# A change to a kernel

A Trainium2 kernel in raw Bass. Each change is traced through the code before it is run; then its result is given, and at the end why.

## The inputs

From the reference program:

~~~python
kernel_name = 'mk_seq_postln_d1_jaxref_r4_f06ab0'
_drawn_inputs = setup_inputs
def setup_inputs(seed: int=0):
    np.random.seed(seed)
    _w = jnp.asarray
    def _L0_attn_setup():
        import jax, jax.numpy as jnp
        import numpy as np
        D_MODEL = 256
        D_STATE = 128
        BATCH = 16
        SEQ = 512
        LN_EPS = 1e-05
        key = jax.random.key(seed)
        ks = jax.random.split(key, 4)
        x = jax.random.normal(ks[0], (BATCH, SEQ, D_MODEL), dtype=jnp.float32)
        A = jax.random.normal(ks[1], (D_STATE, D_STATE), dtype=jnp.float32) * 0.01
        B = jax.random.normal(ks[2], (D_STATE, D_MODEL), dtype=jnp.float32) * 0.01
        C = jax.random.normal(ks[3], (D_MODEL, D_STATE), dtype=jnp.float32) * 0.01
        D = jnp.ones((D_MODEL,), dtype=jnp.float32)
        gamma = jnp.ones((D_MODEL,), dtype=jnp.float32)
        beta = jnp.zeros((D_MODEL,), dtype=jnp.float32)
        return {'x': x, 'A': A, 'B': B, 'C': C, 'D': D, 'gamma': gamma, 'beta': beta}
    _L0_attn_in = _L0_attn_setup()
    def _L0_ffn_setup():
        import jax, jax.numpy as jnp
        import numpy as np
        B, S, H = (2, 1024, 256)
        I = 128
        E = 8
        TOPK = 2
        NGROUP = 2
        TOPK_GROUP = 1
        ROUTED_SCALE = 1.0
        def _silu(x):
            return x * jax.nn.sigmoid(x)
        key = jax.random.key(seed)
        ks = jax.random.split(key, 9)
        def w(k, shape, s=0.05):
            return jax.random.normal(k, shape, dtype=jnp.float32) * s
        return {'hidden_states': jax.random.normal(ks[0], (B, S, H), dtype=jnp.float32), 'router_weight': w(ks[1], (E, H)), 'correction_bias': w(ks[2], (E,)), 'w_gate': w(ks[3], (E, H, I)), 'w_up': w(ks[4], (E, H, I)), 'w_down': w(ks[5], (E, I, H)), 'sw_gate': w(ks[6], (H, I)), 'sw_up': w(ks[7], (H, I)), 'sw_down': w(ks[8], (I, H))}
    _L0_ffn_in = _L0_ffn_setup()
    _d = {'L0_attn_x': _L0_attn_in['x'], 'L0_attn_A': _L0_attn_in['A'], 'L0_attn_B': _L0_attn_in['B'], 'L0_attn_C': _L0_attn_in['C'], 'L0_attn_D': _L0_attn_in['D'], 'L0_attn_gamma': _L0_attn_in['gamma'], 'L0_attn_beta': _L0_attn_in['beta'], 'L0_ffn_router_weight': _L0_ffn_in['router_weight'], 'L0_ffn_correction_bias': _L0_ffn_in['correction_bias'], 'L0_ffn_w_gate': _L0_ffn_in['w_gate'], 'L0_ffn_w_up': _L0_ffn_in['w_up'], 'L0_ffn_w_down': _L0_ffn_in['w_down'], 'L0_ffn_sw_gate': _L0_ffn_in['sw_gate'], 'L0_ffn_sw_up': _L0_ffn_in['sw_up'], 'L0_ffn_sw_down': _L0_ffn_in['sw_down']}
    _x0 = _d['L0_attn_x']
    _d['L0_attn_x'] = jax.random.normal(jax.random.fold_in(jax.random.key(seed), 1), (2, 2048, 256), dtype=_x0.dtype)
    del _x0
    return _d
def setup_inputs(seed=0):
    import zlib
    import numpy as np
    out = dict(_drawn_inputs(seed))
    spreads = {'L0_attn_D': (1.0, 0.2), 'L0_attn_gamma': (1.0, 0.2), 'L0_attn_beta': (0.0, 0.1)}
    factors = {'L0_attn_A': 8.0, 'L0_attn_B': 6.224, 'L0_attn_C': 5.965}
    for name, (base, spread) in spreads.items():
        noise = np.random.default_rng([zlib.crc32(name.encode()), seed]).standard_normal(out[name].shape)
        drawn = base * np.exp(spread * noise) if base else spread * noise
        out[name] = jnp.asarray(drawn.astype(out[name].dtype))
    for name, factor in factors.items():
        out[name] = (out[name] * factor).astype(out[name].dtype)
    return out
~~~

## The kernel

This version passes the check below. Parts that the changes do not touch are left out, as marked.

~~~python
from contextlib import ExitStack
import concourse.bass as bass
from concourse import mybir
ALU = mybir.AluOpType
ACT = mybir.ActivationFunctionType
F32 = mybir.dt.float32
F16 = mybir.dt.float16
I32 = mybir.dt.int32
AX_X = mybir.AxisListType.X
RMAX = bass.bass_isa.ReduceOp.max
P = 128
LN_EPS = 1e-5
MET = 2.0 ** -20
def ssm_moe_kernel(nc, x, A, B, C, D, gamma, beta, router_weight, correction_bias,
                   w_gate, w_up, w_down, sw_gate, sw_up, sw_down, comb_dram, out):
    NB, S, DM = x.shape
    NS = A.shape[0]
    E, _, I = w_gate.shape
    KT = DM // P
    L = NB * S // P
    NCH = P // NB
    WARM = 4
    T4 = 4
    G = L // T4
    GT = T4 * P
    E1 = E + 1
    EPG = E // 2
    assert NS == P and I == P and DM == 2 * P and L % (2 * T4) == 0
    XS = 2.0 ** 11
    WTOP = 14
    with ExitStack() as ctx:
        def sb(name, shape, dt=F32):
            return ctx.enter_context(nc.sbuf_tensor(name, shape, dt))
        def sem(name):
            return ctx.enter_context(nc.semaphore(name))
# ... lines 36 to 38 left out
        states = sb("states", [P, L, P])
# ... lines 40 to 51 left out
        AT = sb("AT", [P, NS])
        BT = sb("BT", [P, KT, NS])
        CT = sb("CT", [P, KT, P])
# ... lines 55 to 79 left out
        comb_all = late[:, 7 * GT:(7 + E) * GT].rearrange("p (e t) -> p e t", e=E)
        x2 = wg[:, :, :, :].rearrange("p e k i -> p (e k i)")[:, 0:2 * T4 * DM].rearrange("p (a t d) -> p a t d", a=2, t=T4)
        y1 = wu[:, :, :, :].rearrange("p e k i -> p (e k i)")[:, 0:T4 * DM].rearrange("p (t d) -> p t d", t=T4)
        z2 = wd[:, :, :].rearrange("p e d -> p (e d)")[:, 0:T4 * DM].rearrange("p (t d) -> p t d", t=T4)
        st = sb("st", [P, 3, T4, 6])
        mv = sb("mv", [P, 3, T4, 2])
# ... lines 86 to 88 left out
        eps = sb("eps", [P, T4])
        x2T = sb("x2T", [P, 2, 2, KT, GT], F16)
        th = sb("th", [P, T4, E])
        score = sb("score", [P, T4, E])
        choice = sb("choice", [P, T4, E])
        more, both = sb("more", [P, T4, E // 2]), sb("both", [P, T4, E // 2])
        top, across, mask, total = (sb(n, [P, T4, 2]) for n in ("top", "across", "mask", "total"))
        ahead, level = sb("ahead", [P, T4, E, E]), sb("level", [P, T4, E, E])
        lower = sb("lower", [P, E, E])
        rank, kept = sb("rank", [P, T4, E]), sb("kept", [P, T4, E])
        h16 = sb("h16", [P, 3, 2, GT], F16)
        comb = sb("comb", [P, T4, E])
        combT = sb("combT", [E, GT])
        bank = [ctx.enter_context(nc.psum_tensor(f"bank{i}", [P, 512], F32)) for i in range(8)]
        ps_scan = bank[4:6]
        ps_xT, ps_mats = bank[0:4], bank[6:8]
        ps_g, ps_u, ps_y = bank[0:2], bank[2:4], bank[4:6]
        ps_comb, ps_misc = bank[6], bank[7]
        x_in = [sem(f"x_in{i}") for i in range(L // T4)]
        x_rest = sem("x_rest")
        AB_in, Cr_in, D_in, vecs_in = sem("AB_in"), sem("Cr_in"), sem("D_in"), sem("vecs_in")
        w_in = [sem(f"w_in{i}") for i in range(3)]
        const_step, consts = sem("const_step"), sem("consts")
        AB_turned, AB_done, Cr_turned, Cr_done = sem("AB_turned"), sem("AB_done"), sem("Cr_turned"), sem("Cr_done")
        xT_turned, xT_first, xT_done = sem("xT_turned"), sem("xT_first"), sem("xT_done")
        seed_clear, scan_mm, scan_tanh = sem("seed_clear"), sem("scan_mm"), sem("scan_tanh")
        met_step, met_part, met_all, met_known = sem("met_step"), sem("met_part"), sem("met_all"), sem("met_known")
        fb_mm, fb_tanh, fb_kept = sem("fb_mm"), sem("fb_tanh"), sem("fb_kept")
        skip_done, res_done = sem("skip_done"), sem("res_done")
        wmax_part, wmax_known, wstep, weights_ready = sem("wmax_part"), sem("wmax_known"), sem("wstep"), sem("weights_ready")
        w_high = [sem(f"w_high{i}") for i in range(5)]
        def ahead_sems(prefix):
            names = ("c_done y1_done st1_done mv1_done scaled1 z1_done st2_done mv2_done x2_ready "
                     "rstd1_ready rstd2_ready x2_turned x2_high x2_low logits_done th_done choice_step route_step").split()
            return {name: sem(prefix + name) for name in names}
        main, again = ahead_sems(""), ahead_sems("again_")
        again_up, again_rstd_step = sem("again_up"), sem("again_rstd_step")
        states_high, states_low, rstd_step, rstd3_ready = sem("states_high"), sem("states_low"), sem("rstd_step"), sem("rstd3_ready")
# ... lines 127 to 135 left out
        out_dram = out.rearrange("b s d -> (b s) d").rearrange("(p l) d -> p l d", l=L)
        chunks = [L // T4 - 1] + list(range(L // T4 - 1))
        pairs = [c * T4 // 2 + j for c in chunks for j in range(T4 // 2)]
        WEIGHT_LOADS = [
            (w_gate.rearrange("e (k p) i -> p (e k) i", p=P), wg[:, 1:E1, :, :].rearrange("p e k i -> p (e k) i"),
             sw_gate.rearrange("(k p) i -> p k i", p=P), wg[:, 0, :, :]),
            (w_up.rearrange("e (k p) i -> p (e k) i", p=P), wu[:, 1:E1, :, :].rearrange("p e k i -> p (e k) i"),
             sw_up.rearrange("(k p) i -> p k i", p=P), wu[:, 0, :, :]),
            (w_down.rearrange("e i d -> i e d"), wd[:, 1:E1, :], sw_down, wd[:, 0, :])]
        NVEC = 3
        FIRST = 2
        HALVES = 2 * (len(pairs) - FIRST)
        PE_AT = {1: (0, 0), 2: (0, 1), 4: (1, 0), 5: (1, 1), 16: (4, 0), 17: (4, 1), 20: (5, 0), 21: (5, 1),
                 24: (6, 0), 25: (6, 1)}
        ACT_AT = {18: 5, 22: 6, 26: 7}
        UP_FROM = 26
        WHOLE = 2
        NUP = 2 * 3 * KT
        CHOICE_STEPS, STEPS = 10, 6
        block = ctx.enter_context(nc.Block())
        @block.sync
        def _(sp):
            def load_x(n):
                parts = [(0, 2, x_in[chunks[n]]), (2, 4, x_rest)] if n == 0 else [(0, 4, x_in[chunks[n]])]
                for t0, t1, arrived in parts:
                    part = slice(chunks[n] * T4 + t0, chunks[n] * T4 + t1)
                    sp.dma_start(xres[:, part, :], x_dram[:, part, :]).then_inc(arrived, 16)
            def load_weights(i):
                routed, to_routed, shared, to_shared = WEIGHT_LOADS[i]
                sp.dma_start(to_routed, routed).then_inc(w_in[i], 16)
                sp.dma_start(to_shared, shared).then_inc(w_in[i], 16)
# ... lines 167 to 185 left out
            def send(tile, count):
                sp.wait_ge(out_ready, tile + count)
                sp.dma_start(out_dram[:, bass.ds(tile, count), :], xskip[:, bass.ds(tile, count), :]).then_inc(out_sent, 16)
            def spread_comb(g):
                sp.wait_ge(combT_ready, g + 1)
                there = comb_dram[:, bass.ds(g * GT, GT)]
                sp.dma_start(there, combT[:, :]).then_inc(comb_written, 16)
                sp.wait_ge(comb_written, (g + 1) * 16)
                for e in range(E):
                    if not isinstance(g, int):
                        sp.wait_ge(h_done, (g - 1) * E + (e + 1))
                    sp.dma_start(comb_all[:, e, :], comb_dram[e, bass.ds(g * GT, GT)].partition_broadcast(P)
                                 ).then_inc(comb_in[e], 16)
# ... lines 199 to 206 left out
        def _(pe):
# ... lines 208 to 210 left out
            for k in range(KT):
                last = pe.transpose(ps_mats[0][:, (k + 1) * P:(k + 2) * P], B_sb[:, k * P:(k + 1) * P], ident[:, :])
            last.then_inc(AB_turned, 1)
            def turn_Cr():
                pe.wait_ge(Cr_in, 16 * 2)
                for k in range(KT):
                    pe.transpose(ps_mats[1][:, k * P:(k + 1) * P], C_sb[:, k, :], ident[:, :])
                for k in range(KT):
                    last = pe.transpose(ps_mats[1][:, KT * P + k * E:KT * P + (k + 1) * E], rw_sb[:, k * P:(k + 1) * P],
                                        ident[0:E, 0:E])
                last.then_inc(Cr_turned, 1)
            def turn_x(n, k):
                pair = pairs[n]
                pe.wait_ge(x_rest if n == 1 else x_in[pair * 2 // T4], 16)
                for j in range(2):
                    last = pe.transpose(ps_xT[(2 * n + k) % 4][:, j * P:(j + 1) * P],
                                        xres[:, pair * 2 + j, k * P:(k + 1) * P], ident[:, :])
                last.then_inc(xT_turned, 1)
            def drive(s, tile):
                if s % 2 == 0 and s < 2 * FIRST:
                    pe.wait_ge(xT_first, s + 2)
                elif s % 2 == 0 and s < L:
                    pe.wait_ge(xT_done, s - 2 * FIRST + 2)
                for k in range(KT):
                    pe.matmul(ps_scan[s % 2][:, 0:P], BT[:, k, :], xT[:, k, tile, :], start=(k == 0), stop=False)
            def scan_step(s, tiles, before):
                if s:
                    pe.wait_ge(scan_tanh, s)
                pe.matmul(ps_scan[s % 2][:, 0:P], AT[:, :], before, start=False, stop=True).then_inc(scan_mm, 1)
                if s + 1 < len(tiles):
                    drive(s + 1, tiles[s + 1])
# ... lines 242 to 249 left out
            for s in range(WARM + L):
# ... lines 251 to 253 left out
                if s == WARM:
                    turn_Cr()
            def piece(e, g, par, sems, halves=(0, 1)):
                for half in halves:
                    if e in (0, 1):
                        if half == 0 and e == 1:
                            pe.wait_ge(sems["y1_done"], g * 2 + 1)
                        elif half == 0 and (not isinstance(g, int) or g):
                            pe.wait_ge(sems["th_done"], g)
                        elif half == 0:
                            pe.wait_ge(Cr_done, 2)
                        dst = ps_misc[:, half * DM:(half + 1) * DM]
                        t = 2 * e + half
                        if isinstance(g, int) and g < WHOLE:
                            last = pe.matmul(dst, states[:, g * T4 + t, :], CT[:, :, :].rearrange("p k d -> p (k d)"),
                                             start=True, stop=True)
                        else:
                            pe.wait_ge(states_low, g - WHOLE + 1)
                            for m, (ps, pc) in enumerate(((0, 0), (0, 1), (1, 0))):
                                last = pe.matmul(dst, states16[:, ps, t, :], C16[:, pc, :, :].rearrange("p k d -> p (k d)"),
                                                 start=(m == 0), stop=(m == 2))
                        last.then_inc(sems["c_done"], 1)
                    elif e in (4, 5):
                        if half == 0 and e == 4:
                            pe.wait_ge(sems["x2_ready"], g * T4 + 2)
                        elif half == 0:
                            pe.wait_ge(sems["x2_low"], g * 2 + 1)
                        for j in range(2):
                            pe.transpose(ps_misc[:, (half * 2 + j) * P:(half * 2 + j + 1) * P],
                                         x2[:, par, 2 * (e - 4) + j, half * P:(half + 1) * P],
                                         ident[:, :]).then_inc(sems["x2_turned"], 1)
                    elif e == 6:
                        if half == 0:
                            pe.wait_ge(sems["x2_low"], g * 2 + 2)
                        for t in (2 * half, 2 * half + 1):
                            n = 0
                            for px, pw in ((0, 0), (0, 1), (1, 0)):
                                for k in range(KT):
                                    last = pe.matmul(ps_misc[:, t * E:(t + 1) * E], x2T[:, par, px, k, t * P:(t + 1) * P],
                                                     rw16[:, pw, k, :], start=(n == 0), stop=(n == 3 * KT - 1))
                                    n += 1
                            last.then_inc(sems["logits_done"], 1)
            def up_products(e, par, b, of=range(NUP)):
                for n in of:
                    ps, w = ((ps_g[b], wg16), (ps_u[b], wu16))[n // (NUP // 2)]
                    m = n % (NUP // 2)
                    pw, px = ((0, 0), (0, 1), (1, 0))[m % 3]
                    last = pe.matmul(ps[:, :], w[:, pw, e, m // 3, :], x2T[:, par, px, m // 3, :],
                                     start=(m == 0), stop=(m == NUP // 2 - 1))
                return last
            def up(g, e, par, b):
                n = g * E1 + e
                if not isinstance(n, int) or n >= 2:
                    pe.wait_ge(gu_done, n - 1)
                if e == 0:
                    pe.wait_ge(main["x2_low"], g * 2 + 2)
                up_products(e, par, b).then_inc(up_done, 1)
            def early_up(n):
                last = up_products(n // NUP, 0, n // NUP, of=(n % NUP,))
                if n % NUP == NUP - 1:
                    last.then_inc(up_done, 1)
            n_up = 0
            for i in range(L):
                s = WARM + L + i
                scan_step(s, tiles, seeds if i == 0 else states[:, i - 1, :])
                if i in PE_AT:
                    e, half = PE_AT[i]
                    piece(e, 0, 0, main, halves=(half,))
                if i == UP_FROM:
                    pe.wait_ge(weights_ready, 5)
                if i >= UP_FROM:
                    for n in (n_up, n_up + 1):
                        early_up(n)
                    n_up += 2
            for n in range(n_up, 2 * NUP):
                early_up(n)
            pe.wait_ge(met_known, 1)
            runs_met = pe.value_load(met[0:1, 0:1], min_val=0, max_val=1)
            with pe.If(runs_met == 0):
                with pe.Fori(0, NCH) as c:
                    with pe.Fori(0, L // 2) as l:
                        for j in range(2):
                            for k in range(KT):
                                pe.matmul(ps_scan[j][:, 0:NB], BT[:, k, :],
                                                 xT[:, k, l * 2 + j, :].rearrange("p (b c) -> p c b", b=NB)[:, c, :],
                                                 start=(k == 0), stop=False)
                            pe.wait_ge(fb_tanh, c * L + l * 2 + (j + 1))
                            pe.matmul(ps_scan[j][:, 0:NB], AT[:, :], fb_state[:, 1 - j, :],
                                      start=False, stop=True).then_inc(fb_mm, 1)
                pe.wait_ge(fb_kept, NCH * L)
                for e in range(E1):
                    piece(e, 0, 0, again)
                for e in range(2):
                    up_products(e, 0, e).then_inc(again_up, 1)
                pe.wait_ge(again["route_step"], STEPS)
            def turn_comb(g):
                pe.wait_ge(main["route_step"], (g + 1) * STEPS)
                if not isinstance(g, int) or g:
                    pe.wait_ge(combT_ready, g)
                for t in range(T4):
                    last = pe.transpose(ps_comb[0:E, t * P:(t + 1) * P], comb[:, t, :], ident[:, :])
                last.then_inc(comb_turned, 1)
            def down_product(e, t, m, start=False):
                ph, pw = ((0, 0), (0, 1), (1, 0))[m]
                return pe.matmul(ps_y[t // 2][:, (t % 2) * DM:(t % 2 + 1) * DM],
                                 h16[:, e % 3, ph, t * P:(t + 1) * P], wd16[:, pw, e, :],
                                 start=start, stop=(e == E1 - 1 and m == 2), skip_group_check=True)
            def down(g, e):
                pe.wait_ge(h_low, g * E1 + (e + 1))
                if e == 0 and (not isinstance(g, int) or g):
                    pe.wait_ge(z2_done, 2 * g)
                for t in range(T4):
                    for m in range(3):
                        last = down_product(e, t, m, start=(e == 0 and t % 2 == 0 and m == 0))
                last.then_inc(down_done, 1)
            def group(g, par, first=False, final=False):
                for e in range(E1):
                    b = (par + e) % 2
                    if e < E1 - 1:
                        if e or not first:
                            up(g, e + 1, par, 1 - b)
                    elif not final:
                        up(g + 1, 0, 1 - par, 1 - b)
                        turn_comb(g + 1)
                    if e:
                        down(g, e - 1)
                    elif not first:
                        down(g - 1, E1 - 1)
                    if not final:
                        piece(e, g + 1, 1 - par, main)
            turn_comb(0)
            group(0, 0, first=True)
            group(1, 1)
            with pe.Fori(1, G // 2 - 1) as two:
                group(two * 2, 0)
                group(two * 2 + 1, 1)
            group(G - 2, 0)
            group(G - 1, 1, final=True)
            pe.wait_ge(h_high, G * E1)
            for t in range(T4):
                for m in range(2):
                    down_product(E1 - 1, t, m)
            pe.wait_ge(h_low, G * E1)
            for t in range(T4):
                down_product(E1 - 1, t, 2).then_inc(last_down, 1)
        @block.scalar
        def _(act):
            def piece(e, g, par, sems):
                if e in (5, 6):
                    half = e - 5
                    act.wait_ge(sems["x2_turned"], g * 8 + 4 * (half + 1))
                    nc.scalar.activation(
                        x2T[:, par, 0, :, half * 2 * P:(half + 1) * 2 * P],
                        ps_misc[:, :].rearrange("p (k t) -> p k t", k=KT), ACT.Copy, scale=XS).then_inc(sems["x2_high"], 1)
                elif e == 7:
                    act.wait_ge(sems["logits_done"], (g + 1) * T4)
                    if not isinstance(g, int) or g:
                        act.wait_ge(sems["choice_step"], g * CHOICE_STEPS)
                    nc.scalar.activation(th[:, :, :], ps_misc[:, 0:T4 * E].rearrange("p (t e) -> p t e", t=T4),
                                         ACT.Tanh, scale=l_un[:, 0:1]).then_inc(sems["th_done"], 1)
            act.wait_ge(seed_clear, 1)
            nc.scalar.activation(act_warm[:, :], seed[:, 0, 0:1], ACT.Silu)
            def step(s, dst):
                act.wait_ge(scan_mm, s + 1)
                nc.scalar.activation(dst, ps_scan[s % 2][:, 0:P], ACT.Tanh).then_inc(scan_tanh, 1)
            for s in range(WARM + L):
                if s in (WARM - 1, WARM + L - 1):
# ... lines 421 to 449 left out
            def silu(g, e, b):
                n = g * E1 + e
                act.wait_ge(up_done, n + 1)
                if not isinstance(n, int) or n >= 2:
                    act.wait_ge(gu_done, n - 1)
                nc.scalar.activation(sg[:, b, :], ps_g[b][:, :], ACT.Silu, scale=g_un[:, 0:1]).then_inc(silu_done, 1)
            def high(g, e, b):
                n = g * E1 + e
                if e:
                    act.wait_ge(h_done, g * E + e)
                else:
                    act.wait_ge(gu_done, n + 1)
                if not isinstance(n, int) or n >= 3:
                    act.wait_ge(down_done, n - 2)
                nc.scalar.activation(h16[:, e % 3, 0, :], h[:, b, :], ACT.Copy).then_inc(h_high, 1)
            def copy_comb(g):
                act.wait_ge(comb_turned, g + 1)
                if not isinstance(g, int) or g:
                    act.wait_ge(comb_written, g * 16)
                nc.scalar.activation(combT[:, :], ps_comb[0:E, 0:GT], ACT.Copy).then_inc(combT_ready, 1)
            def group(g, par, first=False, final=False):
                for e in range(E1):
                    silu(g, e, (par + e) % 2)
                    if e == 0 and first:
                        copy_comb(0)
                    if e == 0 and not first and not final:
                        act.wait_ge(main["c_done"], (g + 1) * T4)
                        nc.scalar.activation(states16[:, 0, :, :], states[:, bass.ds((g + 1) * T4, T4), :],
                                             ACT.Copy, scale=XS).then_inc(states_high, 1)
                    if e == 7 and not final:
                        piece(e, g + 1, 1 - par, main)
                    elif e == 8 and not final:
                        copy_comb(g + 1)
                    high(g, e, (par + e) % 2)
                    if e < 7 and not final:
                        piece(e, g + 1, 1 - par, main)
# ... lines 486 to 493 left out
        def _(dve):
# ... lines 495 to 497 left out
            nc.vector.tensor_copy(AT[:, :], ps_mats[0][:, 0:P])
            nc.vector.tensor_copy(BT[:, :, :].rearrange("p k n -> p (k n)"), ps_mats[0][:, P:(KT + 1) * P]).then_inc(AB_done, 1)
            UN = 2.0 ** -WTOP / XS
            HS = 2.0 ** 15 / (DM * DM * 4)
            WEIGHTS = [
# ... lines 503 to 507 left out
            def greatest(i):
                nc.vector.tensor_reduce(wmax[:, i:i + 1], WEIGHTS[i][1], AX_X, ALU.max,
                                        apply_absolute_value=True).then_inc(wmax_part, 1)
            def scales():
                dve.wait_ge(wmax_known, 1)
# ... lines 513 to 527 left out
            def split(i):
                _, flat, parts = WEIGHTS[i]
                nc.vector.tensor_scalar(parts[:, 0, :], flat, wscale[:, i:i + 1], None, ALU.mult).then_inc(w_high[i], 1)
                dve.wait_ge(w_high[i], 1)
                nc.vector.scalar_tensor_tensor(parts[:, 1, :], flat, wscale[:, i:i + 1], parts[:, 0, :],
                                               ALU.mult, ALU.subtract).then_inc(weights_ready, 1)
            for n in range(FIRST):
                for k in range(KT):
                    dve.wait_ge(xT_turned, 2 * n + k + 1)
                    nc.vector.tensor_copy(xT[:, k, pairs[n] * 2:pairs[n] * 2 + 2, :].rearrange("p j c -> p (j c)"),
                                          ps_xT[2 * n + k][:, 0:2 * P]).then_inc(xT_first, 1)
            dve.wait_ge(Cr_turned, 1)
            nc.vector.tensor_copy(rwT[:, :, :].rearrange("p k n -> p (k n)"),
                                  ps_mats[1][:, KT * P:KT * P + KT * E]).then_inc(Cr_done, 1)
            nc.vector.tensor_copy(CT[:, :, :].rearrange("p k n -> p (k n)"),
                                  ps_mats[1][:, 0:KT * P]).then_inc(Cr_done, 1)
            dve.wait_ge(Cr_done, 2)
            greatest(2)
            greatest(4)
            for i in (0, 1, 3):
                dve.wait_ge(w_in[min(i, 2)], 16 * 2)
                greatest(i)
            scales()
            for i in (0, 1, 3, 2):
                split(i)
            def stats(k, g, src, st_sem, mv_sem, t0, t1):
                for t in range(t0, t1):
                    nc.vector.bn_stats(st[:, k, t, :], src(t)).then_inc(st_sem, 1)
                dve.wait_ge(st_sem, g * T4 + t1)
                nc.vector.memset(carrier[:, :], 0.0)
                for t in range(t0, t1):
                    nc.vector.bn_aggr(mv[:, k, t, :], st[:, k, t, :]).then_inc(mv_sem, 1)
            def piece(e, g, par, sems):
                if e in (1, 2):
                    e -= 1
                    dve.wait_ge(sems["c_done"], g * T4 + 2 * (e + 1))
                    dst, sums = y1[:, 2 * e:2 * e + 2, :], ps_misc[:, :].rearrange("p (j d) -> p j d", j=2)
                    skip = xskip[:, bass.ds(g * T4 + 2 * e, 2), :]
                    if isinstance(g, int) and g < WHOLE:
                        nc.vector.tensor_tensor(dst, sums, skip, ALU.add).then_inc(sems["y1_done"], 1)
                    else:
                        nc.vector.scalar_tensor_tensor(dst, sums, c_un[:, 0:1], skip, ALU.mult, ALU.add
                                                       ).then_inc(sems["y1_done"], 1)
                    dve.wait_ge(sems["y1_done"], g * 2 + (e + 1))
                    stats(0, g, lambda t: y1[:, t, :], sems["st1_done"], sems["mv1_done"], 2 * e, 2 * e + 2)
                    dve.wait_ge(sems["mv1_done"], g * T4 + 2 * (e + 1))
                    for t in (2 * e, 2 * e + 1):
                        nc.vector.scalar_tensor_tensor(y1[:, t, :], y1[:, t, :], mv[:, 0, t, 0:1], gamma_bc[:, :],
                                                       ALU.subtract, ALU.mult).then_inc(sems["scaled1"], 1)
                elif e == 3:
                    dve.wait_ge(sems["rstd1_ready"], g + 1)
                    for t in range(T4):
                        dve.wait_ge(sems["scaled1"], g * T4 + (t + 1))
                        nc.vector.scalar_tensor_tensor(y1[:, t, :], y1[:, t, :], rstd[:, 0, 1, t:t + 1],
                                                       xres[:, g * T4 + t, :], ALU.mult, ALU.add).then_inc(sems["z1_done"], 1)
                    dve.wait_ge(sems["z1_done"], (g + 1) * T4)
                    stats(1, g, lambda t: y1[:, t, :], sems["st2_done"], sems["mv2_done"], 0, T4)
                elif e == 4:
                    dve.wait_ge(sems["rstd2_ready"], g + 1)
                    dve.wait_ge(sems["mv2_done"], (g + 1) * T4)
                    for t in range(T4):
                        nc.vector.tensor_scalar(x2[:, par, t, :], y1[:, t, :], mv[:, 1, t, 0:1],
                                                rstd[:, 1, 1, t:t + 1], ALU.subtract, ALU.mult).then_inc(sems["x2_ready"], 1)
                elif e in (5, 6):
                    half = e - 5
                    dve.wait_ge(sems["x2_high"], g * 2 + half + 1)
                    nc.vector.scalar_tensor_tensor(
                        x2T[:, par, 1, :, half * 2 * P:(half + 1) * 2 * P],
                        ps_misc[:, :].rearrange("p (k t) -> p k t", k=KT), XS,
                        x2T[:, par, 0, :, half * 2 * P:(half + 1) * 2 * P], ALU.mult, ALU.subtract).then_inc(sems["x2_low"], 1)
            tt, ts = nc.vector.tensor_tensor, nc.vector.tensor_scalar
            def choose(g, sems):
                done = 0
                def then(ins):
                    nonlocal done
                    done += 1
                    ins.then_inc(sems["choice_step"], 1)
                    dve.wait_ge(sems["choice_step"], g * CHOICE_STEPS + done)
                dve.wait_ge(sems["th_done"], g + 1)
                then(ts(score[:, :, :], th[:, :, :], 0.5, 0.5, ALU.mult, ALU.add))
                then(tt(choice[:, :, :], score[:, :, :], cbias_bc[:, :].unsqueeze(1).to_broadcast([P, T4, E]), ALU.add))
                by2 = choice[:, :, :].rearrange("p t (q a) -> p t q a", a=2)
                tt(more[:, :, :], by2[:, :, :, 0], by2[:, :, :, 1], ALU.max)
                then(tt(both[:, :, :], by2[:, :, :, 0], by2[:, :, :, 1], ALU.add))
                more2 = more[:, :, :].rearrange("p t (q a) -> p t q a", a=2)
                both2 = both[:, :, :].rearrange("p t (q a) -> p t q a", a=2)
                tt(top[:, :, :], both2[:, :, :, 0], both2[:, :, :, 1], ALU.max)
                then(tt(across[:, :, :], more2[:, :, :, 0], more2[:, :, :, 1], ALU.add))
                then(tt(top[:, :, :], top[:, :, :], across[:, :, :], ALU.max))
                tt(mask[:, :, 0:1], top[:, :, 0:1], top[:, :, 1:2], ALU.is_ge)
                then(tt(mask[:, :, 1:2], top[:, :, 0:1], top[:, :, 1:2], ALU.is_lt))
                by_group = choice[:, :, :].rearrange("p t (q a) -> p t q a", q=2)
                then(tt(by_group, by_group, mask[:, :, :].unsqueeze(3).to_broadcast([P, T4, 2, EPG]), ALU.mult))
                of_j = choice[:, :, :].unsqueeze(2).to_broadcast([P, T4, E, E])
                of_i = choice[:, :, :].unsqueeze(3).to_broadcast([P, T4, E, E])
                tt(ahead[:, :, :, :], of_j, of_i, ALU.is_gt)
                then(tt(level[:, :, :, :], of_j, of_i, ALU.is_equal))
                then(tt(level[:, :, :, :], level[:, :, :, :], lower[:, :, :].unsqueeze(1).to_broadcast([P, T4, E, E]), ALU.mult))
                then(tt(ahead[:, :, :, :], ahead[:, :, :, :], level[:, :, :, :], ALU.add))
                assert done == CHOICE_STEPS, done
            def weigh(g, sems):
                done = 0
                def then(ins):
                    nonlocal done
                    done += 1
                    ins.then_inc(sems["route_step"], 1)
                    dve.wait_ge(sems["route_step"], g * STEPS + done)
                then(nc.vector.tensor_reduce(rank[:, :, :], ahead[:, :, :, :], AX_X, ALU.add))
                flat = [v[:, :, :].rearrange("p t e -> p (t e)") for v in (kept, rank, score)]
                then(nc.vector.scalar_tensor_tensor(flat[0], flat[1], 2.0, flat[2], ALU.is_lt, ALU.mult))
                then(nc.vector.tensor_reduce(total[:, :, 0], kept[:, :, :], AX_X, ALU.add))
                then(ts(total[:, :, 1], total[:, :, 0], 1e-20, None, ALU.add))
                then(nc.vector.reciprocal(total[:, :, 0], total[:, :, 1]))
                if not isinstance(g, int) or g:
                    dve.wait_ge(comb_turned, g)
                then(tt(comb[:, :, :], kept[:, :, :], total[:, :, 0:1].to_broadcast([P, T4, E]), ALU.mult))
                assert done == STEPS, done
            dve.wait_ge(res_done, 2)
            dve.wait_ge(weights_ready, 4)
            for e in range(E1):
                piece(e, 0, 0, main)
                if e == 4:
                    split(4)
            choose(0, main)
            weigh(0, main)
            dve.wait_ge(scan_tanh, WARM + 2 * L)
            nc.vector.tensor_tensor(met_diff[:, :, :],
                                    states[:, L - 1, :].rearrange("p (b c) -> p b c", b=NB)[:, :, 0:NCH - 1],
                                    seed[:, :, 1:NCH], ALU.subtract).then_inc(met_step, 1)
            dve.wait_ge(met_step, 1)
            nc.vector.tensor_reduce(met_row[:, 0:1], met_diff[:, :, :].rearrange("p b c -> p (b c)"), AX_X, ALU.max,
                                    apply_absolute_value=True).then_inc(met_part, 1)
            dve.wait_ge(met_all, 1)
            nc.vector.tensor_scalar(met[:, :], met_row[:, 1:2], MET, None, ALU.is_le).then_inc(met_known, 1)
            dve.wait_ge(met_known, 1)
            runs_met = dve.value_load(met[0:1, 0:1], min_val=0, max_val=1)
            with dve.If(runs_met == 0):
                for e in range(E1):
                    piece(e, 0, 0, again)
                choose(0, again)
                weigh(0, again)
            def inner(g, e, b):
                n = g * E1 + e
                dve.wait_ge(silu_done, n + 1)
                if not isinstance(n, int) or n >= 2:
                    dve.wait_ge(h_low, n - 1)
                if e == 0:
                    nc.vector.scalar_tensor_tensor(h[:, b, :], ps_u[b][:, :], u_un[:, 0:1], sg[:, b, :],
                                                   ALU.mult, ALU.mult).then_inc(gu_done, 1)
                else:
                    nc.vector.scalar_tensor_tensor(gu[:, b, :], ps_u[b][:, :], u_un[:, 0:1], sg[:, b, :],
                                                   ALU.mult, ALU.mult).then_inc(gu_done, 1)
                    dve.wait_ge(gu_done, n + 1)
                    dve.wait_ge(comb_in[e - 1], (g + 1) * 16)
                    nc.vector.tensor_tensor(h[:, b, :], comb_all[:, e - 1, :], gu[:, b, :], ALU.mult).then_inc(h_done, 1)
            def close(step, g, par):
                if step == 0:
                    dve.wait_ge(down_done, (g + 1) * E1)
                    for j in range(2):
                        part = x2[:, par, 2 * j:2 * j + 2, :]
                        nc.vector.scalar_tensor_tensor(z2[:, 2 * j:2 * j + 2, :], ps_y[j][:, :].rearrange("p (j d) -> p j d", j=2), y_un[:, 0:1],
                                                       part, ALU.mult, ALU.add).then_inc(z2_done, 1)
                elif step == 1:
                    dve.wait_ge(z2_done, (g + 1) * 2)
                    stats(2, g, lambda t: z2[:, t, :], st3_done, mv3_done, 0, T4)
                else:
                    dve.wait_ge(rstd3_ready, g + 1)
                    dve.wait_ge(mv3_done, (g + 1) * T4)
                    for t in range(T4):
                        nc.vector.tensor_scalar(xskip[:, g * T4 + t, :], z2[:, t, :], mv[:, 2, t, 0:1],
                                                rstd[:, 2, 1, t:t + 1], ALU.subtract, ALU.mult).then_inc(out_ready, 1)
            def group(g, par, first=False, final=False):
                for e in range(E1):
                    if e == 1 and first:
                        piece(1, 1, 1, main)
                    inner(g, e, (par + e) % 2)
                    if e == 0 and not first and not final:
                        dve.wait_ge(states_high, g + 2 - WHOLE)
                        nc.vector.scalar_tensor_tensor(states16[:, 1, :, :], states[:, bass.ds((g + 1) * T4, T4), :], XS,
                                                       states16[:, 0, :, :], ALU.mult, ALU.subtract).then_inc(states_low, 1)
                    if e in (1, 5, 6) and not first:
                        close((1, 5, 6).index(e), g - 1, 1 - par)
                    if not final:
                        if e > 1 or not first:
                            piece(e, g + 1, 1 - par, main)
                        if e == 7:
                            choose(g + 1, main)
                            weigh(g + 1, main)
            dve.wait_ge(res_done, L // T4)
            group(0, 0, first=True)
            group(1, 1)
            with dve.Fori(1, G // 2 - 1) as two:
                group(two * 2, 0)
                group(two * 2 + 1, 1)
            group(G - 2, 0)
            group(G - 1, 1, final=True)
            g = G - 1
            for half in range(2):
                dve.wait_ge(last_down, 2 * (half + 1))
# ... lines 727 to 737 left out
        def _(pool):
            nc.gpsimd.memset(ident[:, :], 0.0).then_inc(const_step, 1)
            pool.wait_ge(const_step, 1)
            nc.gpsimd.affine_select(out=ident[:, :], in_=ident[:, :], compare_op=ALU.not_equal, fill=1.0, base=0,
                                    pattern=[[-1, P]], channel_multiplier=1).then_inc(consts, 1)
            nc.gpsimd.memset(lower[:, :, :], 1.0).then_inc(const_step, 1)
            pool.wait_ge(const_step, 2)
            nc.gpsimd.affine_select(out=lower[:, :, :], in_=lower[:, :, :], compare_op=ALU.is_gt, fill=0.0, base=0,
                                    pattern=[[1, E], [-1, E]], channel_multiplier=0)
            nc.gpsimd.memset(eps[:, :], LN_EPS)
            nc.gpsimd.memset(neghalf[:, :], -0.5).then_inc(const_step, 1)
            pool.wait_ge(const_step, 3)
            pool.wait_ge(D_in, 16)
            nc.gpsimd.tensor_scalar(D_bc[:, :], D_bc[:, :], 1.0, None, ALU.add).then_inc(const_step, 1)
            pool.wait_ge(const_step, 4)
            def skip(n):
                c = chunks[n]
                pool.wait_ge(x_in[c], 16)
                if n == 0:
                    pool.wait_ge(x_rest, 16)
                nc.gpsimd.tensor_tensor(xskip[:, c * T4:(c + 1) * T4, :], xres[:, c * T4:(c + 1) * T4, :],
                                        D_bc[:, :].unsqueeze(1).to_broadcast([P, T4, DM]), ALU.mult).then_inc(skip_done, 1)
            def residual(n):
                c = chunks[n]
                pool.wait_ge(skip_done, n + 1)
                pool.wait_ge(xT_turned, T4 * (n + 1))
                nc.gpsimd.tensor_tensor(xres[:, c * T4:(c + 1) * T4, :], xres[:, c * T4:(c + 1) * T4, :],
                                        beta_bc[:, :].unsqueeze(1).to_broadcast([P, T4, DM]), ALU.add).then_inc(res_done, 1)
            for n in range(L // T4):
                skip(n)
                if n == 6:
                    pool.wait_ge(wmax_part, 5)
                    nc.gpsimd.partition_all_reduce(wmax_all[:, :], wmax[:, :], P, RMAX).then_inc(wmax_known, 1)
            pool.wait_ge(vecs_in, 16 * NVEC)
            for n in range(L // T4 - 2):
                residual(n)
            def rsqrt(k, g, mv_sem, step_sem, ready, count, t0=0, t1=T4):
                pool.wait_ge(mv_sem, g * T4 + t1)
                nc.gpsimd.tensor_tensor(rstd[:, k, 0, t0:t1], mv[:, k, t0:t1, 1], eps[:, t0:t1], ALU.add).then_inc(step_sem, 1)
                pool.wait_ge(step_sem, count + 1)
                nc.gpsimd.tensor_tensor(rstd[:, k, 1, t0:t1], rstd[:, k, 0, t0:t1], neghalf[:, t0:t1], ALU.pow).then_inc(ready, 1)
            rsqrt(0, 0, main["mv1_done"], rstd_step, main["rstd1_ready"], 0)
            residual(L // T4 - 2)
            rsqrt(1, 0, main["mv2_done"], rstd_step, main["rstd2_ready"], 1)
            residual(L // T4 - 1)
            pool.wait_ge(met_part, 1)
            nc.gpsimd.partition_all_reduce(met_row[:, 1:2], met_row[:, 0:1], P, RMAX).then_inc(met_all, 1)
            pool.wait_ge(met_known, 1)
            runs_met = pool.value_load(met[0:1, 0:1], min_val=0, max_val=1)
            with pool.If(runs_met == 0):
                rsqrt(0, 0, again["mv1_done"], again_rstd_step, again["rstd1_ready"], 0)
                rsqrt(1, 0, again["mv2_done"], again_rstd_step, again["rstd2_ready"], 1)
            def low(g, e, b):
                pool.wait_ge(h_high, g * E1 + (e + 1))
                nc.gpsimd.tensor_tensor(h16[:, e % 3, 1, :], h[:, b, :], h16[:, e % 3, 0, :], ALU.subtract).then_inc(h_low, 1)
            def group(g, par, first=False, final=False):
                count = g * 3 + (2 if first else 1)
                for e in range(E1):
                    low(g, e, (par + e) % 2)
                    if e == 2 and not final:
                        rsqrt(0, g + 1, main["mv1_done"], rstd_step, main["rstd1_ready"], count)
                    elif e == 3 and not final:
                        rsqrt(1, g + 1, main["mv2_done"], rstd_step, main["rstd2_ready"], count + 1)
                    elif e == 5 and not first:
                        rsqrt(2, g - 1, mv3_done, rstd_step, rstd3_ready, count + (0 if final else 2))
            group(0, 0, first=True)
            group(1, 1)
            with pool.Fori(1, G // 2 - 1) as two:
                group(two * 2, 0)
                group(two * 2 + 1, 1)
            group(G - 2, 0)
            group(G - 1, 1, final=True)
            for half in range(2):
                rsqrt(2, G - 1, mv3_done, rstd_step, rstd3_ready, (G - 1) * 3 + 2 + half, 2 * half, 2 * half + 2)
_INS = ["L0_attn_x", "L0_attn_A", "L0_attn_B", "L0_attn_C", "L0_attn_D", "L0_attn_gamma", "L0_attn_beta",
        "L0_ffn_router_weight", "L0_ffn_correction_bias", "L0_ffn_w_gate", "L0_ffn_w_up", "L0_ffn_w_down",
        "L0_ffn_sw_gate", "L0_ffn_sw_up", "L0_ffn_sw_down"]
def kernel(**inputs):
# ... lines 816 to 820 left out
    for name in _INS:
        a = np.ascontiguousarray(inputs[name])
        arrays[f"in_{name}_dram"] = a
        args.append(nc.dram_tensor(f"in_{name}_dram", a.shape, mybir.dt.from_np(a.dtype), kind="ExternalInput").ap())
    shape = inputs["L0_attn_x"].shape
    args.append(nc.dram_tensor("comb_dram", (*inputs["L0_ffn_router_weight"].shape[:1], shape[0] * shape[1]), F32,
                               kind="Internal").ap())
    args.append(nc.dram_tensor("out_0_dram", shape, F32, kind="ExternalOutput").ap())
# ... lines 829 to 832 left out
~~~

## The check

Each version is built for the chip and then run in the instruction-level simulator with its race detector on. The run must end, and the outputs must be finite and agree with the reference within bounds. A version can fail by a data race, a semaphore race, a deadlock, NaN or inf, wrong values, a read of memory that it has not written, or a refusal by the build. The simulator fills memory that was never written with NaN and refuses most reads of bytes that still belong to an earlier tile. The race detector takes semaphore waits and drains, with what follows from them, as order. Queue order serves between TensorE's matmuls and transposes, except in the row-tile case below; on another engine it does not order a compute instruction's write after an earlier compute instruction's read, whatever the distance. It also counts as data races, when nothing orders them, two engines on one PSUM bank and 32-partition quadrant, reads included; two matmuls from different row tiles of one tiling mode into one bank and quadrant; and two Pool instructions in which different Q7 cores both read or both write the same 16 partitions, the cores being counted from each operand's start partition. A wait on an engine's compute instruction covers its earlier compute instructions. Most reads of SBUF or PSUM bytes last written under another tensor's name are refused, padding included.

## Change 1, to the kernel above

~~~diff
--- before.py
+++ after.py
@@ -104,6 +104,7 @@
         ps_xT, ps_mats = bank[0:4], bank[6:8]
         ps_g, ps_u, ps_y = bank[0:2], bank[2:4], bank[4:6]
         ps_comb, ps_misc = bank[6], bank[7]
+        ps_early_C = (bank[6], bank[3])
         x_in = [sem(f"x_in{i}") for i in range(L // T4)]
         x_rest = sem("x_rest")
         AB_in, Cr_in, D_in, vecs_in = sem("AB_in"), sem("Cr_in"), sem("D_in"), sem("vecs_in")
@@ -148,6 +149,7 @@
         PE_AT = {1: (0, 0), 2: (0, 1), 4: (1, 0), 5: (1, 1), 16: (4, 0), 17: (4, 1), 20: (5, 0), 21: (5, 1),
                  24: (6, 0), 25: (6, 1)}
         ACT_AT = {18: 5, 22: 6, 26: 7}
+        EARLY_C = 6
         UP_FROM = 26
         WHOLE = 2
         NUP = 2 * 3 * KT
@@ -312,6 +314,12 @@
                 last = up_products(n // NUP, 0, n // NUP, of=(n % NUP,))
                 if n % NUP == NUP - 1:
                     last.then_inc(up_done, 1)
+            def early_C(n):
+                t, k = n // KT, n % KT
+                dst = ps_early_C[t // 2][:, (t % 2) * DM + k * P:(t % 2) * DM + (k + 1) * P]
+                last = pe.matmul(dst, states[:, T4 + t, :], CT[:, k, :], start=True, stop=True)
+                if k == KT - 1:
+                    last.then_inc(main["c_done"], 1)
             n_up = 0
             for i in range(L):
                 s = WARM + L + i
@@ -319,6 +327,8 @@
                 if i in PE_AT:
                     e, half = PE_AT[i]
                     piece(e, 0, 0, main, halves=(half,))
+                if 0 <= i - EARLY_C < T4 * KT:
+                    early_C(i - EARLY_C)
                 if i == UP_FROM:
                     pe.wait_ge(weights_ready, 5)
                 if i >= UP_FROM:
@@ -346,6 +356,8 @@
                 for e in range(2):
                     up_products(e, 0, e).then_inc(again_up, 1)
                 pe.wait_ge(again["route_step"], STEPS)
+                for e in range(2):
+                    piece(e, 1, 1, again)
             def turn_comb(g):
                 pe.wait_ge(main["route_step"], (g + 1) * STEPS)
                 if not isinstance(g, int) or g:
@@ -379,7 +391,7 @@
                         down(g, e - 1)
                     elif not first:
                         down(g - 1, E1 - 1)
-                    if not final:
+                    if not final and (e > 1 or not first):
                         piece(e, g + 1, 1 - par, main)
             turn_comb(0)
             group(0, 0, first=True)
@@ -557,11 +569,11 @@
                 nc.vector.memset(carrier[:, :], 0.0)
                 for t in range(t0, t1):
                     nc.vector.bn_aggr(mv[:, k, t, :], st[:, k, t, :]).then_inc(mv_sem, 1)
-            def piece(e, g, par, sems):
+            def piece(e, g, par, sems, ps=ps_misc):
                 if e in (1, 2):
                     e -= 1
                     dve.wait_ge(sems["c_done"], g * T4 + 2 * (e + 1))
-                    dst, sums = y1[:, 2 * e:2 * e + 2, :], ps_misc[:, :].rearrange("p (j d) -> p j d", j=2)
+                    dst, sums = y1[:, 2 * e:2 * e + 2, :], ps[:, :].rearrange("p (j d) -> p j d", j=2)
                     skip = xskip[:, bass.ds(g * T4 + 2 * e, 2), :]
                     if isinstance(g, int) and g < WHOLE:
                         nc.vector.tensor_tensor(dst, sums, skip, ALU.add).then_inc(sems["y1_done"], 1)
@@ -648,6 +660,8 @@
                 piece(e, 0, 0, main)
                 if e == 4:
                     split(4)
+                elif e in (5, 6):
+                    piece(e - 4, 1, 1, main, ps=ps_early_C[e - 5])
             choose(0, main)
             weigh(0, main)
             dve.wait_ge(scan_tanh, WARM + 2 * L)
@@ -666,6 +680,9 @@
                     piece(e, 0, 0, again)
                 choose(0, again)
                 weigh(0, again)
+                for e in (1, 2):
+                    piece(e, 1, 1, again)
+                dve.wait_ge(again["scaled1"], 2 * T4)
             def inner(g, e, b):
                 n = g * E1 + e
                 dve.wait_ge(silu_done, n + 1)
@@ -698,8 +715,6 @@
                                                 rstd[:, 2, 1, t:t + 1], ALU.subtract, ALU.mult).then_inc(out_ready, 1)
             def group(g, par, first=False, final=False):
                 for e in range(E1):
-                    if e == 1 and first:
-                        piece(1, 1, 1, main)
                     inner(g, e, (par + e) % 2)
                     if e == 0 and not first and not final:
                         dve.wait_ge(states_high, g + 2 - WHOLE)
@@ -708,7 +723,7 @@
                     if e in (1, 5, 6) and not first:
                         close((1, 5, 6).index(e), g - 1, 1 - par)
                     if not final:
-                        if e > 1 or not first:
+                        if e > 2 or not first:
                             piece(e, g + 1, 1 - par, main)
                         if e == 7:
                             choose(g + 1, main)
@@ -787,6 +802,7 @@
             with pool.If(runs_met == 0):
                 rsqrt(0, 0, again["mv1_done"], again_rstd_step, again["rstd1_ready"], 0)
                 rsqrt(1, 0, again["mv2_done"], again_rstd_step, again["rstd2_ready"], 1)
+                pool.wait_ge(again["mv1_done"], 2 * T4)
             def low(g, e, b):
                 pool.wait_ge(h_high, g * E1 + (e + 1))
                 nc.gpsimd.tensor_tensor(h16[:, e % 3, 1, :], h[:, b, :], h16[:, e % 3, 0, :], ALU.subtract).then_inc(h_low, 1)
~~~

### Trace

1. The hunks, in diff order.
   - `ps_early_C = (bank[6], bank[3])` gives second names to `ps_comb`/`ps_mats[0]` and to `ps_u[1]`/`ps_xT[3]`.
   - `EARLY_C = 6` is a loop offset.
   - `early_C(n)` on PE reads `states[:, 4+t, :]` and `CT`, writes bank 6 or 3, and increments `main["c_done"]`.
   - The PE loop calls it for i = 6..13.
   - The PE `If` gains `piece(0,1,1,again)` and `piece(1,1,1,again)`.
   - PE `group` drops pieces 0 and 1 when `first`.
   - DVE `piece` gets a `ps` argument. `piece(1,1,1)` on bank 6 follows e=5 and `piece(2,1,1)` on bank 3 follows e=6.
   - The DVE `If` gains pieces 1 and 2 of group 1 and a wait `scaled1 >= 8`.
   - DVE `group(0)` loses pieces 1 and 2 of group 1.
   - The Pool `If` gains a wait `mv1_done >= 8`.

2. Sizes: NB=2, S=2048, DM=256, so L=32, G=8, GT=512, KT=2, WARM=4. Each early output is `[128,128]` fp32. With t%2 and k, it fills columns 0..511 of one bank exactly. The operands are fp32 SBUF, and the target is PSUM written by TensorE. All of this is legal.

3. Are the states ready? At i=6, `scan_step` has waited `scan_tanh >= 42`, which covers state 5; n=0 needs state 4. At i=9, n=3 uses state 5. At i=13, n=7 uses state 7, and state 12 is covered. `CT` is covered by `Cr_done >= 2` in `piece(0,0)` at i=1. The inputs are ready.

4. Do the early matmuls clobber the old contents of banks 6 and 3? Bank 6 held the A and B transposes, copied out by DVE with `AB_done`; PE's wait on it is in lines left out, but `drive` needs BT. Bank 3 held x transposes. `drive` at s=30 waits `xT_done >= 30-4+2 = 28`, equal to `HALVES = 2*(16-2) = 28`, and the `FIRST` copies are covered by `xT_first >= 4` at s=2. Both banks are free at i=6.

5. `c_done` counts: `piece(0)` and `piece(1)` of group 0 give 1..4 by i=5. `early_C` at n=1,3,5,7 gives 5..8. DVE waits for 2, 4, 6 and 8. ACT in `group(1)` waits 8 for c_done of group 1+1 = (1+1)*4, and group 2's own products then wait on `states_low`. PE is the only incrementer, so there is no semaphore race and no stall. Each has_written clear with `start=True, stop=True` hits a finished single-matmul output, and the Trainium skill (PSUM page) says the clear touches bits, not data.

6. Is `xskip[4..7]` ready when DVE reads it before the wait `res_done >= 8`? DVE has waited `res_done >= 2`. Pool issues all eight `skip(n)` before `residual(0)`, and a wait on a Pool instruction covers earlier ones. Chunk 1 is skip n=2, so it is covered.

7. Does `piece(1,1)` overwrite y1 still being read? It writes y1[0:2]. The last readers are group 0's `x2_ready` instructions. DVE waited `x2_high >= 1`, which follows `x2_turned >= 4`, which follows PE's `x2_ready >= 2`; tiles 0 and 1 are done. `piece(2,1)` writes y1[2:4] after `x2_high >= 2`, following `x2_turned >= 8` and PE's `x2_low >= 1`, a DVE instruction later than all four `x2_ready`. For `mv[0]`, `piece(3,0)` waited `rstd1_ready >= 1` and `scaled1 >= 4`, so both the Pool and DVE readers have ended. `st[0]` is covered by the `mv1_done` waits.

8. The removed PE pieces took with them `th_done >= 1` and `y1_done >= 3`. The next write of bank 7 is `piece(4,1)`, waiting `x2_ready >= 6`. DVE issues that after `choose(0)`, which waited `th_done >= 1`, so ACT's read of bank 7 is over. `turn_comb(0)` writes bank 6 after `route_step >= 6`, and `weigh(0)` comes after the early read of bank 6. Bank 6 is closed.

9. Bank 3's next writer: `early_up(n)` starts at i=26, two per trip. i=26 gives n=0,1; i=31 gives n=10,11. After the loop n=12..23 run. For n=18..23, n//12 = 1 and (n%12)//6 = 1, so the target is `ps_u[1]`, which is bank 3. Is DVE's `piece(2,1,1, ps=bank[3])` read ordered before it?

10. The PE waits between `early_C(7)` and `early_up(18)` are these.
    - `x2_ready >= 2` (i=16) and `x2_low >= 1` (i=20).
    - `x2_low >= 2` (i=24). DVE increments that inside `piece(6,0)`, and the bank 3 read is issued after it.
    - `weights_ready >= 5` (i=26), the end of `split(4)` after e=4, again before the read.
    - `scan_tanh`, from ACT.
    
    None is a DVE increment at or past the bank 3 read. `met_known`, which would cover it, is waited only after `early_up(23)`.

11. Could ACT carry the order through `scan_tanh`? ACT's printed pieces wait `x2_turned >= 4`, `x2_turned >= 8` and `logits_done >= 4`, all PE increments. `choice_step` is waited only for g > 0. The ACT scan loop itself is partly left out; no printed line there ties it to the new read. Pool's `mv1_done` does not reach PE either. The DVE read waits `c_done >= 8`, which orders it after the write of `early_C`, not before the overwrite by `early_up(18)`.

12. The remaining places: in the `If`, PE's `piece(0,1,1,again)` waits again `th_done >= 1`, then `y1_done >= 3` for e=1; DVE supplies both. Again `c_done` runs to 8. Pool's `mv1_done >= 8` wait keeps its next `rstd[0]` write behind the repeated reads. DVE's `scaled1 >= 8` closes the repeated y1 work. No cycle appears. Later main counts stay 8 for group 1 and 12 for group 2.

13. Weighing: states, y1, mv, xskip and bank 6 all have closing waits. Bank 3 does not. DVE's `tensor_tensor` of `piece(2,1,1)` reads all 128 partitions of it, and `early_up(18)` writes the same bank and quadrants, with no increment after the read that PE waits for. Even if timing usually keeps them apart, the order is absent. The expected first failure is a data race on bank 3.

Verdict before the run: it fails with a data race (chance of passing: 13 in 100).

### Result

The version failed with a data race.

~~~text
PsumBankConflict: PSUM bank conflict (core 0): PE WRITE(bank3) and the earlier DVE READ(bank3) both use PSUM bank 3, partitions 0-31, and nothing orders them: the earlier instruction is DVE instruction #78 and engine PE is only synchronized with DVE instructions through #77.
Prior Instruction I-3478 : DVE TensorTensor wait:S[c_done]>=8 out=[dt.float32@wu_set+512:[[2304, 128], [1, 512]]] in=[dt.float32@bank3_set:[[512, 128], [1, 512]], dt.float32@xskip_set+1536:[[8192, 128], [1, 512]]] op=AluOpType.add  update:S[y1_done]++1
Current Instruction I-650 :  PE Matmult out=[dt.float32@bank3_set:[[512, 128], [1, 512]]] in=[dt.float16@x2T_set:[[4096, 128], [1, 512]], dt.float16@wu16_set+256:[[4608, 128], [1, 128]]] start_tensor_calc=True stop_tensor_calc=False tile_size=(128, 128) tile_position=(0, 0) 
~~~

## Trying a fix

Steps 9 to 11 already found this fault: DVE instruction #78 waits `c_done` >= 8 and reads bank 3 in `piece(2, 1, 1)`; PE's `early_up(18)` overwrites it knowing DVE only through #77. PE needs that read's own increment, the fourth of `main["y1_done"]`.

~~~diff
--- before.py
+++ after.py
@@ -312,4 +312,6 @@
                 up_products(e, par, b).then_inc(up_done, 1)
             def early_up(n):
+                if n == NUP + NUP // 2:
+                    pe.wait_ge(main["y1_done"], 4)
                 last = up_products(n // NUP, 0, n // NUP, of=(n % NUP,))
                 if n % NUP == NUP - 1:
~~~

Pieces 1 and 2 of groups 0 and 1 bring `y1_done` to 4 with the bank 3 read. The wait falls at n = 18, after all scan steps, `early_C(7)` and PE's pieces of group 0 are issued, so DVE needs nothing later from PE. The fifth increment needs later PE products. The same wait covers the fallback's `up_products`. Bank 6 is held by `route_step`. What remains is a hidden fault in the moved y1, mv or bank 7 accesses. Chance of passing: 88 in 100.

The patched version passed the check.

The pass confirms that the added wait removes the reported race and blocks nothing in the checked run; the patched version was not run on a chip. The patch cures the fault with the read's own increment; the try's "PE needs that read's own increment" is too strict, since a wait for an increment of a later DVE compute instruction would cover the read too. It gives up only the freedom of products 18 to 23 to start before that read ends; products 12 to 17, into bank 1, stay free, and all of the change remains. The printed lines show no second place to mend.

## Why change 1 failed

The deciding rule is the check's, and the Trainium skill's PSUM page gives it too: two engines on one bank and quadrant need ordering. Before the change, the last readers of bank 3 ahead of `early_up` were the x copies, covered by `xT_done`, and group 1's C products used `ps_misc`. A chip can be harmed too: the page describes collisions with wrong reads, and a late read could take overwritten sums. The chip case is not run.

The trace in hindsight. The forecast was right, by the real cause. Steps 9 and 10 decided it: products 18 to 23 hit bank 3, and no PE wait reaches past `x2_low >= 2`.

Step 5 is loosely false: "waits 8 for c_done of group 1+1". At g=1, `(g + 1) * T4` is 8, the count after groups 0 and 1; group 2 ends at 12.

Step 4 rested on a left-out wait for bank 6, but the printed `Cr_done >= 2` at i=1 follows `AB_done` on DVE and closes it. Step 11 rested on ACT's partly left-out scan loop; the message settles that no order came from there.

Step 12 is false in "DVE supplies both": `y1_done` is a DVE increment, but `th_done` is incremented by ACT, in its `piece` at e=7. The wait is still met, so the verdict does not change.

The pass of the patched version, which adds only this wait, agrees with the other closings; it does not test each alone.

To carry over. When early results are parked in a PSUM bank that a later matmul will reuse, find an increment made by the read itself, or by a later compute instruction or drain of the reading engine, and check that TensorE waits for it, directly or through another engine, before the first reuse; an increment of the instruction just before the read is not enough.
